# A change to a kernel

A Trainium2 kernel in raw Bass. Each change is traced through the code before it is run; then its result is given, and at the end why.

## The inputs

The reference program's inputs, by name, type and shape:

~~~text
x: float32 [2, 1024, 256]
ctx_1024: float32 [2, 77, 256]
g_xattn: float32 [2]
g_ffn: float32 [2]
L0_xattn_W: float32 [256, 256]
L0_xattn_b: float32 [256]
L0_ffn_ln1_g: float32 [256]
L0_ffn_ln1_b: float32 [256]
L0_ffn_w1: float32 [1024, 256]
L0_ffn_b1: float32 [1024]
L0_ffn_ln2_g: float32 [1024]
L0_ffn_ln2_b: float32 [1024]
L0_ffn_w2: float32 [256, 1024]
L0_ffn_b2: float32 [256]
L1_xattn_Wk1: float32 [256, 256]
L1_xattn_Wq1: float32 [256, 256]
L1_xattn_Wv1: float32 [256, 256]
L1_xattn_Wk2: float32 [256, 256]
L1_xattn_Wq2: float32 [256, 256]
L1_xattn_Wv2: float32 [256, 256]
L1_xattn_W1: float32 [256, 256]
L1_xattn_b1: float32 [256]
L1_xattn_W2: float32 [256, 256]
L1_xattn_b2: float32 [256]
L1_xattn_gamma: float32 [256]
L1_xattn_beta: float32 [256]
L1_ffn_Wg: float32 [256, 8]
L1_ffn_bg: float32 [8]
L1_ffn_W1: float32 [8, 256, 1024]
L1_ffn_b1: float32 [8, 1024]
L1_ffn_W2: float32 [8, 1024, 256]
L1_ffn_b2: float32 [8, 256]
~~~

## The kernel

This version passes the check below. Parts that the changes do not touch are left out, as marked.

~~~python
from contextlib import ExitStack
import concourse.bass as bass
from concourse import mybir
F32 = mybir.dt.float32
BF16 = mybir.dt.bfloat16
I32 = mybir.dt.int32
U32 = mybir.dt.uint32
ALU = mybir.AluOpType
ACT = mybir.ActivationFunctionType
X = mybir.AxisListType.X
P = 128
MAGIC = 1.5 * 2.0 ** 23
# ... lines 13 to 20 left out
):
    B, S, D = x.shape
    C = ctx_in.shape[1]
    H = w1.shape[0]
    E = Wg.shape[1]
    DC, HC = D // P, H // P
    NT = B * S // P
    TB = S // P
    G = 4
    GB = TB // G
# ... lines 31 to 37 left out
    assert D == 256 and S == 1024 and H == 1024 and TILES % U == 0 and TB == GB * G
    EW = 2 * DC * H + 2 * HC * D
    BLK = 1024
    EBLK = EW // 2 // BLK
    BITS = 3
    assert E <= 1 << BITS
    EARLY = 5
# ... lines 45 to 49 left out
    with ExitStack() as stack:
        def sem(name):
            return stack.enter_context(nc.semaphore(name))
# ... lines 53 to 55 left out
        def bank(k):
            return ps[:, k, :]
# ... lines 58 to 71 left out
        logits = keep("logits", [P, NT, E])
        Wg_s = keep("Wg_s", [P, DC, E])
        bg_s = keep("bg_s", [P, E])
        e2b_s = keep("e2b_s", [E, D])
        zero_col = keep("zero_col", [P, 1])
        def expert_w1(e, part):
            return EWS[:, e, part * DC * H:(part + 1) * DC * H].rearrange("p (c h) -> p c h", c=DC)
        def expert_w2(e):
            return EWS[:, e, 2 * DC * H:EW].rearrange("p (m a d) -> p m a d", m=HC, a=2)
        def block_parts(e, k):
# ... lines 82 to 84 left out
            return tuple(expert_w2(e)[:, m:m + HC // 2, part, :] for part in range(2))
# ... lines 86 to 181 left out
        first_v, then_v, nT_v, n_v, QmT_v, P_v, PT_v = carve(
            [GB * DC * G * P, GB * DC * G * P, DC * S, TB * D, DC * S, S, S])
        assert 2 * GB * DC * G * P >= 4 * H and 2 * GB * DC * G * P + DC * S + TB * D <= NG * G * D + NG * DC * G * P
        assert 2 * GB * DC * G * P <= EW // 2
        nT = nT_v.rearrange("p (c s) -> p c s", c=DC)
        QmT = QmT_v.rearrange("p (c s) -> p c s", c=DC)
        n3 = n_v.rearrange("p (t d) -> p t d", t=TB)
# ... lines 189 to 195 left out
        VP = sb3o("VP", [P, TB, DV])
        acc = sb3o("acc", [P, B, GB, G, D])
        s2raw = sb3o("s2raw", [P, B, GB, G, C])
        negmax = sb3o("negmax", [P, TB])
        rowsum = sb3o("rowsum", [P, TB])
        rowinv = sb3o("rowinv", [P, TB])
# ... lines 202 to 259 left out
        both = EWS[:, 0:2, :].rearrange("p e n -> p (e n)").bitcast(F32).rearrange(
            "p (t k d) -> p t k d", t=NT, k=K)
        stage_done, waited_alone = sem("stage_done"), sem("waited_alone")
        in_x = [sem(f"in_x{g}") for g in range(NG)]
        in_first, in_w12, in_w, in_gates = sem("in_first"), sem("in_w12"), sem("in_w"), sem("in_gates")
        in_vec, in_vec2, in_late = sem("in_vec"), sem("in_vec2"), sem("in_late")
        block_in = [sem("block_in0"), sem("block_in1")]
        block_high, block_split = sem("block_high"), sem("block_split")
        const_made, gates_made = sem("const_made"), sem("gates_made")
        su_psum, su_copied, su_abs, su_scale, su_rounded, su_tern = (sem(n) for n in (
            "su_psum", "su_copied", "su_abs", "su_scale", "su_rounded", "su_tern"))
        a_moments, a_rstd, a_h, a_hT = (sem(n) for n in ("a_moments", "a_rstd", "a_h", "a_hT"))
        a_shifted, a_probs, a_pT, a_total, a_relu, a_centred = (sem(n) for n in (
# ... lines 273 to 279 stand in the diff
            "f_scaled", "f_q", "f_qT_psum", "f_qT", "f_y"))
        c_moments, c_rstd, c_n, c_nT_psum, c_nT = (sem(n) for n in (
            "c_moments", "c_rstd", "c_n", "c_nT_psum", "c_nT"))
        c_qm_psum, c_qm, c_vp_psum, c_vp = (sem(n) for n in ("c_qm_psum", "c_qm", "c_vp_psum", "c_vp"))
        c_scores, c_max, c_exp, c_pT_psum, c_pT, c_att, c_acc = (sem(n) for n in (
            "c_scores", "c_max", "c_exp", "c_pT_psum", "c_pT", "c_att", "c_acc"))
        d_moments = [sem(f"d_moments{g}") for g in range(GB)]
        d_rstd = [sem(f"d_rstd{g}") for g in range(GB)]
        d_shift, d_exp, d_pT, d_norm2, d_nT, d_bias = (sem(n) for n in (
# ... lines 289 to 297 stand in the diff
        m_rows = [sem(f"m_rows{u}") for u in range(U)]
        m_out = [sem(f"m_out{u}") for u in range(U)]
# ... lines 300 to 306 stand in the diff
            eng.wait_ge(s, n)
            eng.sem_inc(waited_alone, 1)
        def stage_end(eng, n):
            eng.drain().then_inc(stage_done, 1)
            wait_alone(eng, stage_done, 5 * n)
        END_1, END_2, END_3, END_5 = 1, 2, 3, 4
        class Ring:
            def __init__(self, name, first, size, steps, groups):
                self.first, self.size, self.steps, self.groups = first, size, steps, groups
                self.full = [sem(f"{name}_full{k}") for k in range(size)]
                self.read = [sem(f"{name}_read{k}") for k in range(size)]
            def use(self, turn, g, what, half=0):
                use = turn * self.groups * sum(size for _, size in self.steps)
                for name, size in self.steps:
                    if name == what:
                        return use + g * size + half
                    use += self.groups * size
            def bank(self, *which):
                return bank(self.first + self.use(*which) % self.size)
            def wait(self, eng, *which):
                n = self.use(*which)
                eng.wait_ge(self.full[n % self.size], n // self.size + 1)
            def free(self, *which):
                return self.read[self.use(*which) % self.size]
            def fill(self, eng, *which):
                n = self.use(*which)
                if n >= self.size:
# ... lines 334 to 341 stand in the diff
            return ap.unsqueeze(1).to_broadcast([P, G, ap.shape[-1]])
        B2_BANKS = (4, 6, 0, 4)
        LATE = (E - 1 - EARLY) * EBLK
        SU_TRANSPOSED = {1: "W", 5: "Wq1", 6: "Wk1", 7: "Wq2", 8: "Wv1"}
        block = stack.enter_context(nc.Block())
        @block.sync
        def _(sp):
            def vec(dst, src, s):
                sp.dma_start(dst, src.partition_broadcast(P)).then_inc(s, 16)
            def mat(dst, src, s):
                sp.dma_start(dst, src.rearrange("(c p) n -> p c n", p=P)).then_inc(s, 16)
            def group_in(g):
                sp.dma_start(res[:, G * g:G * (g + 1), :], x_tiles[:, G * g:G * (g + 1), :]).then_inc(in_x[g], 16)
# ... lines 355 to 367 left out
            for name, src in (("Wq1", Wq1), ("Wk1", Wk1), ("Wq2", Wq2), ("Wv1", Wv1), ("Wk2", Wk2), ("Wv2", Wv2)):
                mat(raw[name], src, in_w)
# ... lines 370 to 374 left out
            for dst, src in ((F1_s, F1), (F2_s, F2), (Wg_s, Wg)):
                mat(dst[:], src, in_late)
            sp.dma_start(e2b_s[:], e2b).then_inc(in_late, 16)
            for dst, src in ((f2b_s, f2b), (gamma_s, gamma), (beta_s, beta), (bg_s, bg)):
                vec(dst[:], src, in_late)
# ... lines 380 to 409 left out
            def store_split(b, g):
                sp.wait_ge(d_lo, GB * b + g + 1)
                sp.dma_start(split_rows[(TB * b + G * g) * P:(TB * b + G * (g + 1)) * P, :].rearrange(
# ... lines 413 to 431 left out
            for n in range(NT // Z):
                sp.dma_start(both[:, Z * n:Z * (n + 1), :, :].rearrange("p j k d -> p j (k d)"),
                             choice_rows[n * Z * P * K:(n + 1) * Z * P * K, :].rearrange(
                                 "(j p k) d -> p j (k d)", p=P, k=K)).then_inc(z_in[n], 16)
            for n in range(NT // Z):
                sp.wait_ge(z_sum, n + 1)
                sp.dma_start(out_tiles[:, Z * n:Z * (n + 1), :], res[:, Z * n:Z * (n + 1), :]).then_inc(z_out, 16)
            sp.wait_ge(z_out, 16 * (NT // Z))
        @block.gpsimd
        def _(pool):
# ... lines 442 to 449 left out
            pool.affine_select(out=ident[:], in_=ident[:], compare_op=ALU.not_equal, fill=1.0,
                               base=0, pattern=[[-1, P]], channel_multiplier=1)
            pool.affine_select(out=ident16[:], in_=ident16[:], compare_op=ALU.not_equal, fill=1.0,
                               base=0, pattern=[[-1, P]], channel_multiplier=1)
            pool.affine_select(out=causal[:], in_=causal[:], compare_op=ALU.is_ge, fill=MASKED,
# ... lines 455 to 467 left out
            def a_add_b2(g):
                pool.wait_ge(a_centred, g + 1)
                r = res[:, G * g:G * (g + 1), :]
                pool.tensor_tensor(r, r, rows4(b2_s[:]), ALU.add).then_inc(a_b2, 1)
# ... lines 472 to 518 left out
            def split_late(first, end):
                for at in range(first, end):
                    n = EARLY + at // EBLK
                    split_block(n, ORDER[n], at % EBLK)
            def d_rsqrt(b, g, n):
                pool.wait_ge(d_moments[g], 4 * b + n + 1)
                rsqrt(rstd[:, GB + g, :], moments[:, GB + g, :, 1], 1.0, L1_EPS if n < 3 else LN_EPS,
                      minus_half[:], d_rstd[g])
            def add_bias(b, g):
                pool.wait_ge(d_nT, GB * b + g + 1)
                a = acc[:, b, g, :, :]
                pool.tensor_tensor(a, a, rows4(f2b_s[:]), ALU.add).then_inc(d_bias, 1)
            for b in range(B + 1):
                if 0 < b < B:
                    for g in range(GB):
                        c_rsqrt(b, g)
                if b == 0:
# ... lines 536 to 560 stand in the diff
            pool.iota(iota_e[:], pattern=[[1, E]], base=0, channel_multiplier=0,
                      allow_small_or_imprecise_dtypes=True)
            pool.iota(iota_p[:], pattern=[[1, P]], base=0, channel_multiplier=0,
                      allow_small_or_imprecise_dtypes=True)
            pool.iota(iota_j[:], pattern=[[1, TILES]], base=0, channel_multiplier=0,
                      allow_small_or_imprecise_dtypes=True)
            pool.iota(code_in[:], pattern=[[0, NT], [1, K]], base=1, channel_multiplier=K,
                      allow_small_or_imprecise_dtypes=True)
            pool.iota(code_tile[:], pattern=[[K * P, NT], [0, K]], base=0, channel_multiplier=0,
                      allow_small_or_imprecise_dtypes=True)
            pool.iota(pad_row[:], pattern=[[0, 1]], base=SLOTS + 1, channel_multiplier=1,
                      allow_small_or_imprecise_dtypes=True)
            pool.drain()
            pool.affine_select(out=strictly_lower[:], in_=strictly_lower[:], compare_op=ALU.is_gt, fill=0.0,
                               base=0, pattern=[[1, P]], channel_multiplier=-1)
            pool.drain().then_inc(r_const, 1)
# ... lines 577 to 606 left out
        def _(act):
# ... lines 608 to 622 left out
            def su_copy(n):
# ... lines 624 to 627 left out
                elif n in SU_TRANSPOSED:
                    act.activation(raw[SU_TRANSPOSED[n] + "T"].rearrange("p c d -> p (c d)"), at, ACT.Copy)
                elif n == 14:
# ... lines 631 to 634 left out
                elif n < 17:
# ... lines 636 to 640 left out
            def a_copy(g, what, dst, n, done):
                for c in range(n):
                    a_ring.wait(act, 0, g, what, c)
                    src = a_ring.bank(0, g, what, c)[0:dst(c).shape[0], :]
                    act.activation(dst(c), src.bitcast(BF16) if what == "qT" else src, ACT.Copy
                                   ).then_inc(a_ring.free(0, g, what, c), 1)
# ... lines 647 to 666 left out
            for g in range(NG):
                a_copy(g, "pT", lambda c: probsT[:, g, :], 1, a_pT)
            for n in range(7, 11):
                su_copy(n)
            for g in range(NG):
                act.wait_ge(a_total, g + 1)
                for h in range(2):
                    a_ring.wait(act, 0, g, "att", h)
                    for j in (2 * h, 2 * h + 1):
                        last = act.activation(h1[:, g, j, :],
                                              a_ring.bank(0, g, "att", h)[:, (j % 2) * D:(j % 2 + 1) * D],
                                              ACT.Relu, scale=total[:, g, j:j + 1])
                    last.then_inc(a_ring.free(0, g, "att", h), 1)
# ... lines 680 to 694 left out
            act.wait_ge(a_inverseT_psum, 1)
# ... lines 696 to 716 left out
            def c_copy_nT(b, g):
                act.wait_ge(c_nT_psum, GB * b + g + 1)
                for c in range(DC):
                    last = act.activation(nT[:, c, g * 512:(g + 1) * 512], bank(DC * g + c), ACT.Copy)
# ... lines 721 to 741 left out
            def c_copy_vp(b, i):
                act.wait_ge(c_vp_psum, TB * b + i + 1)
                act.activation(VP[:, i, :], bank((8 + i) % 5)[:, 0:DV], ACT.Copy).then_inc(c_vp, 1)
            def c_tile(b, i):
                L = (i + 1) * P
                act.wait_ge(c_max, TB * b + i + 1)
                if i:
                    act.wait_ge(c_pT_psum, TB * b + i)
                act.activation(Pr[:, 0:L], ps[:, 0:2, :].rearrange("p a n -> p (a n)")[:, 0:L], ACT.Exp,
                               bias=negmax[:, i:i + 1], accum_out=rowsum[:, i:i + 1]).then_inc(c_exp, 1)
                act.wait_ge(c_pT_psum, TB * b + i + 1)
                act.activation(PT[:, 0:L], ps[:, 2:4, :].rearrange("p a n -> p (a n)")[:, 0:L],
                               ACT.Copy).then_inc(c_pT, 1)
            def d_exponential(b, g):
                act.wait_ge(d_shift, GB * b + g + 1)
# ... lines 757 to 767 stand in the diff
            def d_copy_nT(b, g):
                d_copy(b, g, "nT", lambda c: ffT[:, g, c, :], DC, d_nT)
            def d_copy_pre(b, g):
                if b:
                    act.wait_ge(d_stored, 16 * GB * b)
                d_copy(b, g, "pre", lambda c: preT[:, g, c, :], DC, d_pre, bias=f1b_s)
            def d_copy_n4T(b, g):
                d_copy(b, g, "n4T", lambda c: ffT[:, g, c, :], DC, d_n4T)
            def d_relu_norm3(b, g):
                act.wait_ge(d_norm3, GB * b + g + 1)
                act.activation(acc[:, b, g, :, :], acc[:, b, g, :, :], ACT.Relu).then_inc(d_relu, 1)
            def d_high(b, g):
                act.wait_ge(d_n4, GB * b + g + 1)
                act.activation(split3[:, g, :, 0:D], acc[:, b, g, :, :], ACT.Copy).then_inc(d_hi, 1)
            for b in range(B):
                y = b - 1
                if y >= 0:
                    d_exponential(y, 0)
# ... lines 786 to 788 left out
                if y >= 0:
                    d_exponential(y, 1)
                    d_copy_pT(y, 0)
                c_copy_qm(b, 0)
                c_copy_qm(b, 1)
                if y >= 0:
                    d_copy_pT(y, 1)
                c_copy_qm(b, 2)
                c_copy_qm(b, 3)
                for i in range(TB):
                    c_copy_vp(b, i)
                for i in range(TB):
# ... lines 801 to 805 left out
                    if i < 2:
                        d_copy_nT(y, i)
                    elif i == 2:
                        d_copy_pre(y, 0)
                    elif i == 3:
                        d_copy_pre(y, 1)
                    elif i == 5:
                        d_relu_norm3(y, 0)
                    elif i == 6:
                        d_relu_norm3(y, 1)
                    elif i == 7:
                        d_high(y, 0)
                        d_high(y, 1)
                if y >= 0:
                    d_copy_n4T(y, 0)
                    d_copy_n4T(y, 1)
            def high_late(first, end):
# ... lines 823 to 836 stand in the diff
            act.wait_ge(r_cT_psum, 1)
            for n in range(NT // 4):
                last = act.activation(combineT[:, 4 * n:4 * n + 4, :].rearrange("e t p -> e (t p)"),
                                      ps[0:E, 4 + n, :], ACT.Copy)
            last.then_inc(r_cT, 1)
            for k in range(EBLK):
                high_block(E - 1, ORDER[E - 1], k)
            def hidden(j, v, e):
                act.wait_ge(m_hid_psum, j + 1)
                for m in range(HC):
                    last = act.activation(hid[:, v, m * P:(m + 1) * P],
                                          bank(2 + 2 * v + m // 4)[:, (m % 4) * P:(m % 4 + 1) * P],
                                          ACT.Gelu_apprx_tanh, bias=expert_b1[:, bass.ds(e * HC + m, 1)])
# ... lines 850 to 852 left out
            act.wait_ge(r_expert, 1)
# ... lines 854 to 860 left out
        def _(dve):
# ... lines 862 to 887 left out
            for g in range(NG):
                a_ring.wait(dve, 0, g, "scores")
# ... lines 890 to 894 left out
                dve.sem_inc(a_ring.free(0, g, "scores"), 1)
# ... lines 896 to 947 left out
            dve.tensor_tensor(inverse_parts[:, :, :, 2], cols(rest, 3), inverse_parts[:, :, :, 1], ALU.subtract
                              ).then_inc(a_inverse, 1)
# ... lines 950 to 986 left out
            def c_moments_of(b, g):
                group_moments(lambda j: res[:, TB * b + G * g + j, :], g, c_moments)
            def c_normalise(b, g):
                dve.wait_ge(c_rstd, GB * b + g + 1)
                normalise(lambda j: n3[:, G * g + j, :], lambda j: res[:, TB * b + G * g + j, :], g)
# ... lines 992 to 1011 left out
            def c_attended(b, i):
                g, j = i // G, i % G
                dve.wait_ge(c_att, TB * b + i + 1)
# ... lines 1015 to 1019 left out
                dve.tensor_scalar(s2raw[:, b, g, j, :], o[:, D:DV], rowinv[:, i:i + 1], None, ALU.mult
                                  ).then_inc(c_acc, 1)
            def c_tile(b, i):
                L = (i + 1) * P
                dve.wait_ge(c_scores, TB * b + i + 1)
# ... lines 1025 to 1028 left out
            def d_shift_scores(b, g):
                dve.drain()
                dve.tensor_reduce(top3[:, g, :], s2raw[:, b, g, :, :], X, ALU.max)
                dve.drain()
                dve.tensor_tensor(s2raw[:, b, g, :, :], s2raw[:, b, g, :, :], cols(top3[:, g, :], C),
                                  ALU.subtract).then_inc(d_shift, 1)
            def norm_start(b, g):
                group_moments(lambda j: acc[:, b, g, j, :], GB + g, d_moments[g])
                for j in range(G):
                    a = acc[:, b, g, j, :]
                    dve.scalar_tensor_tensor(a, a, moments[:, GB + g, j, 0:1], gamma_s[:],
                                             ALU.subtract, ALU.mult)
            def norm_end(b, g, n):
                dve.drain()
                dve.wait_ge(d_rstd[g], 4 * b + n + 1)
                for j in range(G):
                    a = acc[:, b, g, j, :]
# ... lines 1046 to 1053 stand in the diff
                dve.drain()
                dve.reciprocal(total3[:, g, :], total3[:, g, :])
                dve.drain()
                for h, at, read in halves(b, g, "att"):
                    for j in (2 * h, 2 * h + 1):
                        a = acc[:, b, g, j, :]
                        last = dve.scalar_tensor_tensor(a, at[:, (j % 2) * D:(j % 2 + 1) * D],
                                                        total3[:, g, j:j + 1], a, ALU.mult, ALU.add)
                    last.then_inc(read, 1)
                dve.drain()
            def d_norm1_to_norm2(b, g):
                norm_end(b, g, 0)
                d_attended(b, g)
                norm_start(b, g)
            def d_end_norm2(b, g):
                norm_end(b, g, 1)
                dve.drain().then_inc(d_norm2, 1)
            def d_leaky_relu(b, g):
                dve.wait_ge(d_pre, GB * b + g + 1)
                dve.scalar_tensor_tensor(ffT[:, g, :, :], preT[:, g, :, :], 0.2, preT[:, g, :, :],
                                         ALU.mult, ALU.max).then_inc(d_hT, 1)
            def d_fed_forward(b, g):
                dve.wait_ge(d_bias, GB * b + g + 1)
                for h, at, read in halves(b, g, "ff"):
                    a = acc[:, b, g, 2 * h:2 * h + 2, :].rearrange("p j d -> p (j d)")
                    dve.tensor_tensor(a, at, a, ALU.add).then_inc(read, 1)
                dve.drain()
                norm_start(b, g)
            def d_end_norm3(b, g):
                norm_end(b, g, 2)
                dve.drain().then_inc(d_norm3, 1)
            def d_to_stream(b, g):
                r = res[:, TB * b + G * g:TB * b + G * (g + 1), :]
                dve.wait_ge(d_relu, GB * b + g + 1)
                dve.scalar_tensor_tensor(r, acc[:, b, g, :, :], gates[:, 1:2], r, ALU.mult, ALU.add)
                dve.drain()
                group_moments(lambda j: res[:, TB * b + G * g + j, :], GB + g, d_moments[g])
            def d_norm4(b, g):
                dve.wait_ge(d_rstd[g], 4 * b + 4)
                normalise(lambda j: acc[:, b, g, j, :], lambda j: res[:, TB * b + G * g + j, :], GB + g)
                dve.drain().then_inc(d_n4, 1)
            def d_low(b, g):
                dve.wait_ge(d_hi, GB * b + g + 1)
# ... lines 1097 to 1107 stand in the diff
                    c_moments_of(b, 0)
                    c_moments_of(b, 1)
                if y >= 0:
                    d_shift_scores(y, 0)
                if b:
                    c_normalise(b, 0)
                    c_normalise(b, 1)
                if y >= 0:
                    d_shift_scores(y, 1)
                    norm_start(y, 0)
                    norm_start(y, 1)
                    d_norm1_to_norm2(y, 0)
                    d_norm1_to_norm2(y, 1)
                for i in range(TB):
# ... lines 1122 to 1124 left out
                    if i < 2:
                        d_end_norm2(y, i)
                    elif i == 3:
                        d_leaky_relu(y, 0)
                    elif i == 4:
                        d_leaky_relu(y, 1)
                        d_fed_forward(y, 0)
                    elif i == 5:
                        d_fed_forward(y, 1)
                        d_end_norm3(y, 0)
                    elif i == 6:
                        d_end_norm3(y, 1)
                        d_to_stream(y, 0)
                        d_to_stream(y, 1)
                    elif i == 7:
                        d_norm4(y, 0)
                        d_norm4(y, 1)
                c_attended(b, TB - 1)
                if y >= 0:
                    d_low(y, 0)
# ... lines 1145 to 1158 stand in the diff
            dve.tensor_tensor(pe_exp[:], logits[:], cols(gsum[:], E), ALU.subtract).then_inc(r_shift, 1)
            dve.wait_ge(r_exp, 1)
            dve.tensor_reduce(gsum[:], pe_exp[:], X, ALU.add)
            for t in range(NT):
                dve.max(gtop[:, t, :], pe_exp[:, t, :])
            dve.drain()
            for t in range(NT):
                dve.max_index(gidx[:, t, :], gtop[:, t, :], pe_exp[:, t, :])
            dve.tensor_reduce(denom[:], gtop[:, :, 0:K], X, ALU.add)
            dve.drain()
            dve.scalar_tensor_tensor(denom[:], gsum[:], 1e-8, denom[:], ALU.mult, ALU.add)
            dve.tensor_copy(gidx_f[:], gidx[:, :, 0:K])
            dve.drain()
            dve.reciprocal(denom[:], denom[:])
            dve.wait_ge(r_const, 1)
# ... lines 1174 to 1177 left out
            dve.tensor_tensor(count[:], onehot[:, :, 0, :], onehot[:, :, 1, :], ALU.add).then_inc(r_count, 1)
# ... lines 1179 to 1185 left out
            dve.wait_ge(r_prefix, 1)
# ... lines 1187 to 1220 left out
            dve.drain().then_inc(r_expert, 1)
# ... lines 1222 to 1237 left out
            for a, part in enumerate((code_in, code_tile)):
                dve.tensor_tensor(coded[:, :, a, :], hot_hi[:], cols(part[:].rearrange("p t k -> p (t k)"), TILES),
                                  ALU.mult)
            lo_flat = place_lo[:].rearrange("p t k -> p (t k)")
            for q in range(NTK // 8):
                if q >= 2:
                    dve.wait_ge(r_hot_used, q - 1)
                dve.tensor_tensor(hot_lo[:, q % 2, :, :], iota_p[:].unsqueeze(1).to_broadcast([P, 8, P]),
                                  cols(lo_flat[:, 8 * q:8 * q + 8], P), ALU.is_equal).then_inc(r_hot, 1)
            dve.wait_ge(r_code, 1)
# ... lines 1248 to 1329 left out
            for n in range(NT // Z):
                dve.wait_ge(z_in[n], 16)
                for k in range(K):
                    for t in range(Z * n, Z * (n + 1)):
# ... lines 1334 to 1338 left out
        def _(pe):
# ... lines 1340 to 1349 left out
            def su_step(n):
# ... lines 1351 to 1353 left out
                elif n == 14:
                    pe.wait_ge(su_copied, 14)
                elif n > 2:
# ... lines 1357 to 1362 left out
                elif n in SU_TRANSPOSED:
# ... lines 1364 to 1367 left out
                elif n == 2:
# ... lines 1369 to 1371 left out
                elif n == 3:
# ... lines 1373 to 1376 left out
                elif n == 4:
                    pe.wait_ge(su_abs, 1)
                    last = pe.matmul(at[:, 0:2], ones, w_abs, start=True, stop=True)
                elif n == 9:
                    last = pe.transpose(at[:, 0:E * HC + DC], bias_rows, ident[0:E * HC + DC, 0:E * HC + DC])
                elif n == 10:
# ... lines 1383 to 1386 left out
                elif n == 11:
# ... lines 1388 to 1390 left out
                elif n == 12:
# ... lines 1392 to 1394 left out
                elif n == 13:
# ... lines 1396 to 1398 left out
                elif n == 14:
# ... lines 1400 to 1402 left out
                elif n < 17:
# ... lines 1404 to 1420 left out
            for g in range(NG):
                pe.wait_ge(a_h, g + 1)
                for c in range(DC):
                    at, full = a_ring.fill(pe, 0, g, "hT", c)
                    for j in range(G):
                        last = pe.transpose(at[:, j * P:(j + 1) * P], h1[:, g, j, c * P:(c + 1) * P], ident[:])
                    last.then_inc(full, 1)
            pe.wait_ge(su_copied, 4)
            for g in range(NG):
                pe.wait_ge(a_hT, g + 1)
                at, full = a_ring.fill(pe, 0, g, "scores")
# ... lines 1432 to 1434 left out
                last.then_inc(full, 1)
# ... lines 1436 to 1439 left out
            for g in range(NG):
                pe.wait_ge(a_probs, g + 1)
                at, full = a_ring.fill(pe, 0, g, "pT")
                for j in range(G):
                    last = pe.transpose(at[0:C, j * P:(j + 1) * P], probs[:, g, j, :], ident[:])
                last.then_inc(full, 1)
            for n in range(7, 11):
                su_step(n)
            for g in range(NG):
                pe.wait_ge(a_pT, g + 1)
                for h in range(2):
                    at, full = a_ring.fill(pe, 0, g, "att", h)
# ... lines 1452 to 1454 left out
                    last.then_inc(full, 1)
            for n in range(11, 19):
                su_step(n)
            for g in range(NG):
                pe.wait_ge(a_q, g + 1)
                at, full = a_ring.fill(pe, 0, g, "qT")
# ... lines 1461 to 1464 left out
                last.then_inc(full, 1)
            pe.wait_ge(a_inverse, 1)
# ... lines 1467 to 1470 left out
            last.then_inc(a_inverseT_psum, 1)
# ... lines 1472 to 1516 left out
            def c_queries(b, g):
                pe.wait_ge(c_nT, GB * b + g + 1)
                if b and g == 0:
                    pe.wait_ge(c_acc, TB * b)
                for o in range(DC):
                    product(bank((4 + DC * g + o) % 5), lambda c: M1[:, c, o * P:(o + 1) * P],
                            lambda c: nT[:, c, g * 512:(g + 1) * 512]).then_inc(c_qm_psum, 1)
            def c_values(b, i):
                if 1 <= i <= 4:
                    pe.wait_ge(c_qm, DC * GB * b + i)
                elif i > 4:
                    pe.wait_ge(c_vp, TB * b + i - 4)
                product(bank((8 + i) % 5)[:, 0:DV], lambda c: nT[:, c, i * P:(i + 1) * P],
                        lambda c: WVA[:, b, c, :]).then_inc(c_vp_psum, 1)
            def c_score(b, i):
                L = (i + 1) * P
                for h in range((L + 511) // 512):
                    n = min(512, L - h * 512)
                    for c in range(DC):
                        last = pe.matmul(bank(h)[:, 0:n], QmT[:, c, i * P:(i + 1) * P],
                                         nT[:, c, h * 512:h * 512 + n], start=(c == 0),
# ... lines 1538 to 1540 left out
                                         start=False, stop=True)
                last.then_inc(c_scores, 1)
            def c_tile(b, i):
                pe.wait_ge(c_exp, TB * b + i + 1)
                for j in range(i + 1):
                    last = pe.transpose(bank(2 + j // 4)[:, (j % 4) * P:(j % 4 + 1) * P],
                                        Pr[:, j * P:(j + 1) * P], ident[:])
                last.then_inc(c_pT_psum, 1)
                if i + 1 < TB:
                    c_score(b, i + 1)
                pe.wait_ge(c_pT, TB * b + i + 1)
                if i:
                    pe.wait_ge(c_acc, TB * b + i)
                product(bank(4)[:, 0:DV], lambda j: PT[:, j * P:(j + 1) * P],
# ... lines 1555 to 1575 stand in the diff
                    last.then_inc(full, 1)
            def d_norm2T(b, g):
                pe.wait_ge(d_norm2, GB * b + g + 1)
                d_transposes(b, g, "nT")
# ... lines 1580 to 1592 stand in the diff
                    last.then_inc(full, 1)
            def d_norm4T(b, g):
                pe.wait_ge(d_n4, GB * b + g + 1)
# ... lines 1596 to 1602 stand in the diff
                last.then_inc(full, 1)
            for b in range(B):
                y = b - 1
                if b:
                    c_transposes(b, 0)
                    d_probsT(y, 0)
                    c_transposes(b, 1)
                c_queries(b, 0)
                if y >= 0:
                    d_probsT(y, 1)
                    d_attention(y, 0)
                c_queries(b, 1)
                for i in range(TB):
                    c_values(b, i)
                    if y >= 0 and i == 3:
                        d_attention(y, 1)
                pe.wait_ge(c_vp, TB * (b + 1))
                c_score(b, 0)
                for i in range(TB):
                    c_tile(b, i)
                    if y < 0:
                        continue
                    if i < 2:
                        d_norm2T(y, i)
                    elif i == 2:
                        d_first(y, 0)
                        d_first(y, 1)
                    elif i == 3:
                        d_second(y, 0)
                    elif i == 4:
                        d_second(y, 1)
                if y >= 0:
                    for g in range(GB):
# ... lines 1636 to 1644 stand in the diff
            flat_count = count[:].rearrange("p t e -> p (t e)")
            pe.matmul(bank(0)[:, 0:NT * E], strictly_lower[:], flat_count, start=True, stop=True)
            pe.matmul(bank(1)[:, 0:NT * E], ones5[:], flat_count, start=True, stop=True).then_inc(r_prefix, 1)
            pe.wait_ge(r_combine, 1)
            for t in range(NT):
                last = pe.transpose(ps[0:E, 4 + t // 4, (t % 4) * P:(t % 4 + 1) * P], combine[:, t, :], ident[:])
            last.then_inc(r_cT_psum, 1)
            pe.wait_ge(r_cT, 1)
            def second_biases(n):
                for j in range(4):
                    last = pe.matmul(bank(B2_BANKS[n] + j // 2)[:, (j % 2) * D:(j % 2 + 1) * D],
                                     combineT[:, 4 * n + j, :], e2b_s[:], start=True, stop=True)
                last.then_inc(r_b2, 1)
            second_biases(0)
            second_biases(1)
            for q in range(NTK // 8):
                pe.wait_ge(r_hot, q + 1)
# ... lines 1662 to 1666 left out
                last.then_inc(r_hot_used, 1)
                if q == NTK // 8 - 1:
                    pe.drain().then_inc(r_code, 1)
# ... lines 1670 to 1712 left out
            pe.wait_ge(r_expert, 1)
# ... lines 1714 to 1742 left out
def expert_w1_at(EWS, e, part, DC, H):
    mine = EWS[:, bass.ds(e, 1), :].rearrange("p o n -> p (o n)")
    return lambda c, m: mine[:, part * DC * H + c * H + m * P:part * DC * H + c * H + (m + 1) * P]
# ... lines 1746 to 1773 left out
~~~

## The check

Each version is built for the chip and then run in the instruction-level simulator with its race detector on. The run must end, and the outputs must be finite and agree with the reference within bounds. A version can fail by a data race, a semaphore race, a deadlock, NaN or inf, wrong values, a read of memory that it has not written, or a refusal by the build. The simulator fills memory that was never written with NaN and refuses most reads of bytes that still belong to an earlier tile.

## Change 1, to the kernel above

~~~diff
--- before.py
+++ after.py
@@ -273,7 +273,7 @@
             "a_shifted", "a_probs", "a_pT", "a_total", "a_relu", "a_centred"))
         a_rounded, a_q, a_qT, a_b2 = (sem(n) for n in ("a_rounded", "a_q", "a_qT", "a_b2"))
         in_b1, in_b1_rows, b1_high, b1_left = (sem(n) for n in ("in_b1", "in_b1_rows", "b1_high", "b1_left"))
-        a_inverse, a_inverseT_psum, a_inverseT = (sem(n) for n in ("a_inverse", "a_inverseT_psum", "a_inverseT"))
+        a_inverse, a_inverseT_psum = sem("a_inverse"), sem("a_inverseT_psum")
         f_hidden, f_gelu, f_mean, f_sq, f_rstd = (sem(n) for n in (
             "f_hidden", "f_gelu", "f_mean", "f_sq", "f_rstd"))
         f_scaled, f_q, f_qT_psum, f_qT, f_y = (sem(n) for n in (
@@ -289,9 +289,9 @@
             "d_shift", "d_exp", "d_pT", "d_norm2", "d_nT", "d_bias"))
         d_pre, d_hT, d_norm3, d_relu, d_n4, d_hi, d_lo, d_n4T, d_stored = (sem(n) for n in (
             "d_pre", "d_hT", "d_norm3", "d_relu", "d_n4", "d_hi", "d_lo", "d_n4T", "d_stored"))
-        r_const, r_exp, r_count, r_prefix, r_hot, r_hot_used, r_code, r_rows, r_expert = (
+        r_const, r_exp, r_count, r_prefix, r_hot, r_hot_used, r_code, r_expert = (
             sem(n) for n in ("r_const", "r_exp", "r_count", "r_prefix", "r_hot", "r_hot_used",
-                             "r_code", "r_rows", "r_expert"))
+                             "r_code", "r_expert"))
         r_shift, r_combine, r_cT_psum, r_cT, r_b2, r_b2_in = (sem(n) for n in (
             "r_shift", "r_combine", "r_cT_psum", "r_cT", "r_b2", "r_b2_in"))
         r_packed = sem("r_packed")
@@ -300,7 +300,7 @@
         m_src = sem("m_src")
         m_xT_psum, m_xT, m_hid_psum, m_hid, m_hid16, m_y_psum, m_y = (sem(n) for n in (
             "m_xT_psum", "m_xT", "m_hid_psum", "m_hid", "m_hid16", "m_y_psum", "m_y"))
-        Z = 2
+        Z = 4
         z_in = [sem(f"z_in{n}") for n in range(NT // Z)]
         z_sum, z_out = sem("z_sum"), sem("z_out")
         def wait_alone(eng, s, n):
@@ -334,8 +334,12 @@
                     eng.wait_ge(self.read[n % self.size], n // self.size)
                 return self.bank(*which), self.full[n % self.size]
         a_ring = Ring("a_ring", 0, 6, (("hT", 2), ("scores", 1), ("pT", 1), ("att", 2), ("qT", 1)), NG)
-        d_ring = Ring("d_ring", 5, 3, (("pT", 1), ("att", 2), ("nT", 2), ("pre", 2), ("ff", 2), ("n4T", 2),
-                                       ("logits", 1)), GB)
+        D_STEPS = (("pT", 1), ("att", 2), ("nT", 2), ("pre", 2), ("ff", 2), ("n4T", 2), ("logits", 1))
+        beside_ring, last_ring = Ring("beside", 5, 3, D_STEPS, GB), Ring("last", 0, 6, D_STEPS, GB)
+        def d_ring(b):
+            return beside_ring if b < B - 1 else last_ring
+        def d_turn(b):
+            return b if b < B - 1 else 0
         def cols(ap, n):
             return ap.unsqueeze(len(ap.shape)).to_broadcast(list(ap.shape) + [n])
         def rows4(ap):
@@ -536,25 +540,29 @@
                     for k in range(EBLK):
                         split_block(EARLY - 1, EARLY - 1, k)
                 else:
-                    last_turn = b == B
+                    y, last_turn = b - 1, b == B
                     for g in range(GB):
-                        d_rsqrt(b - 1, g, 0)
+                        d_rsqrt(y, g, 0)
                     if last_turn:
                         split_late(0, 2)
-                    d_rsqrt(b - 1, 0, 1)
+                        d_rsqrt(y, 0, 1)
+                        split_late(2, 3)
+                        add_bias(y, 0)
+                        d_rsqrt(y, 1, 1)
+                        split_late(3, 4)
+                        add_bias(y, 1)
+                    else:
+                        for g in range(GB):
+                            d_rsqrt(y, g, 1)
+                        for g in range(GB):
+                            add_bias(y, g)
+                    for g in range(GB):
+                        d_rsqrt(y, g, 2)
                     if last_turn:
-                        split_late(2, 4)
-                    d_rsqrt(b - 1, 1, 1)
-                    if last_turn:
-                        split_late(4, 5)
+                        split_late(4, 6)
                     for g in range(GB):
-                        add_bias(b - 1, g)
-                    if last_turn:
-                        split_late(5, 7)
-                    for n in range(2, 4):
-                        for g in range(GB):
-                            d_rsqrt(b - 1, g, n)
-            split_late(7, LATE)
+                        d_rsqrt(y, g, 3)
+            split_late(6, LATE)
             stage_end(pool, END_3)
             pool.memset(strictly_lower[:], 1.0)
             pool.memset(ones5[:], 1.0)
@@ -757,11 +765,11 @@
                 act.activation(s2raw[:, b, g, :, :], s2raw[:, b, g, :, :], ACT.Exp).then_inc(d_exp, 1)
             def d_copy(b, g, what, dst, n, done, **how):
                 for c in range(n):
-                    d_ring.wait(act, b, g, what, c)
-                    src = d_ring.bank(b, g, what, c)
+                    d_ring(b).wait(act, d_turn(b), g, what, c)
+                    src = d_ring(b).bank(d_turn(b), g, what, c)
                     bias = {"bias": how["bias"][:, c:c + 1]} if how else {}
                     act.activation(dst(c), src[0:dst(c).shape[0], :], ACT.Identity if how else ACT.Copy, **bias
-                                   ).then_inc(d_ring.free(b, g, what, c), 1)
+                                   ).then_inc(d_ring(b).free(d_turn(b), g, what, c), 1)
                 act.drain().then_inc(done, 1)
             def d_copy_pT(b, g):
                 d_copy(b, g, "pT", lambda c: p2T[:, g, :], 1, d_pT)
@@ -823,14 +831,24 @@
                 for at in range(first, end):
                     n = EARLY + at // EBLK
                     high_block(n, ORDER[n], at % EBLK)
-            for part in (d_exponential, d_copy_pT, d_copy_nT, d_copy_pre, d_relu_norm3, d_high, d_copy_n4T):
-                if part == d_copy_nT:
-                    act.wait_ge(c_acc, TB * B)
-                    high_late(0, 6)
-                elif part == d_relu_norm3:
-                    high_late(6, LATE)
+            y = B - 1
+            for part in (d_exponential, d_copy_pT):
                 for g in range(GB):
-                    part(B - 1, g)
+                    part(y, g)
+            act.wait_ge(c_acc, TB * B)
+            high_late(0, 4)
+            d_copy_nT(y, 0)
+            d_copy_pre(y, 0)
+            high_late(4, 5)
+            d_copy_nT(y, 1)
+            d_copy_pre(y, 1)
+            high_late(5, 6)
+            for g in range(GB):
+                d_relu_norm3(y, g)
+            high_late(6, LATE)
+            for g in range(GB):
+                d_high(y, g)
+                d_copy_n4T(y, g)
             stage_end(act, END_3)
             act.wait_ge(r_shift, 1)
             act.activation(pe_exp[:], pe_exp[:], ACT.Exp).then_inc(r_exp, 1)
@@ -1046,8 +1064,8 @@
                     dve.scalar_tensor_tensor(a, a, rstd[:, GB + g, j:j + 1], beta_s[:], ALU.mult, ALU.add)
             def halves(b, g, what):
                 for h in range(2):
-                    d_ring.wait(dve, b, g, what, h)
-                    yield h, d_ring.bank(b, g, what, h), d_ring.free(b, g, what, h)
+                    d_ring(b).wait(dve, d_turn(b), g, what, h)
+                    yield h, d_ring(b).bank(d_turn(b), g, what, h), d_ring(b).free(d_turn(b), g, what, h)
             def d_attended(b, g):
                 dve.wait_ge(d_exp, GB * b + g + 1)
                 dve.tensor_reduce(total3[:, g, :], s2raw[:, b, g, :, :], X, ALU.add)
@@ -1097,11 +1115,11 @@
                 dve.tensor_tensor(split3[:, g, :, D:2 * D], acc[:, b, g, :, :], split3[:, g, :, 0:D],
                                   ALU.subtract).then_inc(d_lo, 1)
             def d_logits(b, g):
-                d_ring.wait(dve, b, g, "logits")
+                d_ring(b).wait(dve, d_turn(b), g, "logits")
                 t = TB * b + G * g
                 dve.tensor_tensor(logits[:, t:t + G, :],
-                                  d_ring.bank(b, g, "logits")[:, 0:G * E].rearrange("p (j e) -> p j e", j=G),
-                                  rows4(bg_s[:]), ALU.add).then_inc(d_ring.free(b, g, "logits"), 1)
+                                  d_ring(b).bank(d_turn(b), g, "logits")[:, 0:G * E].rearrange("p (j e) -> p j e", j=G),
+                                  rows4(bg_s[:]), ALU.add).then_inc(d_ring(b).free(d_turn(b), g, "logits"), 1)
             for b in range(B):
                 y = b - 1
                 if b:
@@ -1145,14 +1163,28 @@
                     d_low(y, 1)
                     d_logits(y, 0)
                     d_logits(y, 1)
+            y = B - 1
             for g in range(GB):
-                d_shift_scores(B - 1, g)
+                d_shift_scores(y, g)
             for g in range(GB):
-                norm_start(B - 1, g)
-            for part in (d_norm1_to_norm2, d_end_norm2, d_leaky_relu, d_fed_forward, d_end_norm3, d_to_stream, d_norm4,
-                         d_low, d_logits):
-                for g in range(GB):
-                    part(B - 1, g)
+                norm_start(y, g)
+            for g in range(GB):
+                d_norm1_to_norm2(y, g)
+                d_end_norm2(y, g)
+            d_leaky_relu(y, 0)
+            d_fed_forward(y, 0)
+            d_leaky_relu(y, 1)
+            d_end_norm3(y, 0)
+            d_fed_forward(y, 1)
+            d_to_stream(y, 0)
+            d_end_norm3(y, 1)
+            d_norm4(y, 0)
+            d_to_stream(y, 1)
+            d_low(y, 0)
+            d_norm4(y, 1)
+            d_low(y, 1)
+            for g in range(GB):
+                d_logits(y, g)
             stage_end(dve, END_3)
             dve.tensor_reduce(gsum[:], logits[:], X, ALU.max)
             dve.drain()
@@ -1555,21 +1587,21 @@
                         lambda j: VP[:, j, :], i + 1).then_inc(c_att, 1)
             def d_transposes(b, g, what):
                 for c in range(DC):
-                    at, full = d_ring.fill(pe, b, g, what, c)
+                    at, full = d_ring(b).fill(pe, d_turn(b), g, what, c)
                     for j in range(G):
                         last = pe.transpose(at[:, j * P:(j + 1) * P], acc[:, b, g, j, c * P:(c + 1) * P],
                                             ident[:])
                     last.then_inc(full, 1)
             def d_probsT(b, g):
                 pe.wait_ge(d_exp, GB * b + g + 1)
-                at, full = d_ring.fill(pe, b, g, "pT")
+                at, full = d_ring(b).fill(pe, d_turn(b), g, "pT")
                 for j in range(G):
                     last = pe.transpose(at[0:C, j * P:(j + 1) * P], s2raw[:, b, g, j, :], ident[:])
                 last.then_inc(full, 1)
             def d_attention(b, g):
                 pe.wait_ge(d_pT, GB * b + g + 1)
                 for h in range(2):
-                    at, full = d_ring.fill(pe, b, g, "att", h)
+                    at, full = d_ring(b).fill(pe, d_turn(b), g, "att", h)
                     for j in (2 * h, 2 * h + 1):
                         last = pe.matmul(at[:, (j % 2) * D:(j % 2 + 1) * D], p2T[:, g, j * P:(j + 1) * P],
                                          V2[:, b, :], start=True, stop=True)
@@ -1580,13 +1612,13 @@
             def d_first(b, g):
                 pe.wait_ge(d_nT, GB * b + g + 1)
                 for o in range(DC):
-                    at, full = d_ring.fill(pe, b, g, "pre", o)
+                    at, full = d_ring(b).fill(pe, d_turn(b), g, "pre", o)
                     product(at, lambda c: F1_s[:, c, o * P:(o + 1) * P], lambda c: ffT[:, g, c, :]
                             ).then_inc(full, 1)
             def d_second(b, g):
                 pe.wait_ge(d_hT, GB * b + g + 1)
                 for h in range(2):
-                    at, full = d_ring.fill(pe, b, g, "ff", h)
+                    at, full = d_ring(b).fill(pe, d_turn(b), g, "ff", h)
                     for j in (2 * h, 2 * h + 1):
                         last = product(at[:, (j % 2) * D:(j % 2 + 1) * D],
                                        lambda c: ffT[:, g, c, j * P:(j + 1) * P], lambda c: F2_s[:, c, :])
@@ -1596,7 +1628,7 @@
                 d_transposes(b, g, "n4T")
             def d_gate_logits(b, g):
                 pe.wait_ge(d_n4T, GB * b + g + 1)
-                at, full = d_ring.fill(pe, b, g, "logits")
+                at, full = d_ring(b).fill(pe, d_turn(b), g, "logits")
                 for j in range(G):
                     last = product(at[:, j * E:(j + 1) * E], lambda c: ffT[:, g, c, j * P:(j + 1) * P],
                                    lambda c: Wg_s[:, c, :])
@@ -1636,9 +1668,20 @@
                         d_norm4T(y, g)
                     for g in range(GB):
                         d_gate_logits(y, g)
-            for part in (d_probsT, d_attention, d_norm2T, d_first, d_second, d_norm4T, d_gate_logits):
+            y = B - 1
+            for part in (d_probsT, d_attention):
                 for g in range(GB):
-                    part(B - 1, g)
+                    part(y, g)
+            d_norm2T(y, 0)
+            d_first(y, 0)
+            d_norm2T(y, 1)
+            d_second(y, 0)
+            d_first(y, 1)
+            d_second(y, 1)
+            for g in range(GB):
+                d_norm4T(y, g)
+            for g in range(GB):
+                d_gate_logits(y, g)
             stage_end(pe, END_3)
             pe.wait_ge(r_const, 1)
             pe.wait_ge(r_count, 1)
~~~

### Trace

1. The diff, in order.
 - Semaphores: drops `a_inverseT` and `r_rows`.
 - `Z` goes from 2 to 4: size of `z_in`, and the final load, sum and store groups.
 - `d_ring` becomes a function. `beside_ring` has banks 5..7 and serves b < B-1; `last_ring` has banks 0..5 and serves b = B-1, with turn 0.
 - Pool, last turn: order of `d_rsqrt`, `split_late`, `add_bias`.
 - ACT `d_copy`, DVE `halves` and `d_logits`, PE fills: ring accessor.
 - ACT, DVE and PE last turns: new interleaving of groups 0 and 1 over `acc`, `ffT`, `preT`, `split3`.

2. Constants. `combineT` is filled from `ps[0:E, 4 + n, :]` for n < NT//4, and `B2_BANKS` has four entries, so NT = 16. TB = 8, hence B = 2, G = 4, GB = 2. EW = 4096 + 4096 = 8192 and EBLK = 4. `E <= 8`; with E = 8, LATE = 2*4 = 8, which fits the printed `split_late(7, LATE)` of the old code.

3. Are the removed names still used? The printed lines use only `a_inverseT_psum`, and no printed line uses `r_rows`. The lines after `act.wait_ge(a_inverseT_psum, 1)` are left out, so this cannot be shown completely.

4. Semaphore budget. `last_ring` adds 12, two names go, and `z_in` shrinks from 8 to 4: net +6. The Trainium skill's overview gives 256 per core. The printed declarations sum to about 149 plus 2U, so exhaustion is not indicated, though reserved ones are unseen.

5. Z = 4: n runs 0..3. Loads cover `both[:, 4n:4n+4]` and rows from n*4*P*K, which tile 16 tiles exactly. The DVE loop waits `z_in[n]` 16 and walks `range(Z * n, Z * (n + 1))`; each load has its own semaphore, so 16 means that load has landed. The store waits `z_sum` n+1, and the last wait is 64, the sum of four stores. The increment of `z_sum` is in left-out lines. All printed ranges scale with Z.

6. Ring numbering for the last turn: pT 0,1; att 2..5; nT g0 6,7, g1 8,9; pre g0 10,11, g1 12,13; ff g0 14,15, g1 16,17; n4T 18..21; logits 22,23. PE now issues 6,7,10,11,8,9,14,15,12,13,16,17. Does out-of-number issue break the counts? Per slot (n mod 6): slot 0 gets 0,6,12,18; slot 1 gets 1,7,13,19; slot 2 gets 2,8,14,20; slot 3 gets 3,9,15,21; slot 4 gets 4,10,16,22; slot 5 gets 5,11,17,23. Each is ascending, so `full` value n//6+1 names the right fill. `read` increments alternate between ACT and DVE, but each next fill waits for n//6, so two never compete.

7. Bank hand-over into `last_ring`. Uses 0..5 have no read wait. Bank 0,1 held scores; PE `c_tile` has waited `c_exp` for tile 7, and that exponential follows the DVE maximum through `c_max`. Banks 2,3 held Pr transposes; PE waited `c_pT` 16. Bank 4 held the attended product read by DVE `c_attended(b, 7)`. PE writes it in `d_attention(1,1)` after `d_pT`, which rests on `d_exp`, on `d_shift`, issued after `dve.drain()` following `c_attended`. That closes bank 4.

8. Bank 5 belongs to both rings. The last turn 0 use of it is n4T 21 (21 mod 3 = 0), read by ACT; PE waited for that in `d_gate_logits(0, 1)` through `d_n4T`. The logits went to banks 6 and 7, outside `last_ring`. Turns: `beside_ring` sees only turn 0 and `last_ring` only turn 0.

9. Deadlock walk, start. Pool: rsqrt n=0 both, split 0,1, rsqrt(0,1), split 2, add_bias(0). DVE: norm1_to_norm2(0) gives `d_moments[0]` 6, end_norm2(0) needs rstd from rsqrt(0,1). ACT first does high 0..3. If two staging buffers recycle after a split, block 3 needs split 1, already ahead of any wait on ACT's nT copy. PE norm2T(0) then feeds copy_nT(0), which frees add_bias(0).

10. Middle. PE first(0) fills 10, needing `read[4]` 1 and 11 needing `read[5]` 1: DVE attended(1), which waits on nothing from first(0). ACT copy_pre(0), high 4 (split 2 done), copy_nT(1). PE norm2T(1) needs DVE end_norm2(1), needing Pool rsqrt(1,1), placed after add_bias(0). PE second(0), fill 14, needs `read[2]` 2: copy_nT(1). It also needs `d_hT` from leaky(0), which needs copy_pre(0). No cycle.

11. DVE fed_forward(0) needs ff0; leaky(1) needs copy_pre(1), which needs PE first(1) issued after second(0): satisfied. ff0's reads are not needed for first(1), whose slots 0,1 need only ACT's reads of 6,7. end_norm3(0) needs rsqrt(0,2), after add_bias(1), which needs copy_nT(1). fed_forward(1) needs second(1), whose `d_hT` came from leaky(1), and fill 16 needs ACT's read of 10.

12. End. Pool split 4,5 needs ACT high 5, placed before both relus; block 5 needs split 3. DVE to_stream(0), end_norm3(1), norm4(0) with rsqrt(0,3), to_stream(1). Only then does low(0) wait for `d_hi`, behind ACT high 6,7 (splits 4,5 done). If block 7 needed split 6, Pool's rsqrt(1,3) has its moments from to_stream(1), so it also proceeds. d_high(1) needs norm4(1), which follows low(0), served by d_high(0) issued earlier. PE norm4T(0), (1) follow `d_n4`. All engines reach the end.

13. Data hazards. Could add_bias(0) change `acc` under PE's transposes? `d_nT` 3 comes from ACT after both copies of group 0. Is `split3` written over a live `preT`, if they alias? d_high(0) follows relu(1), which waited `d_norm3`, after leaky(1). The guard `act.wait_ge(d_stored, 32)` remains before each pre copy. ACT's n4T copy overwrites `ffT` group 0 after PE's second(0), which completes ahead of the transposes.

14. DVE neighbours: the Trainium skill's vector page warns that back-to-back reads of fresh results can be stale. end_norm2(0) directly follows norm_start(0), but `norm_end` opens with `dve.drain()`. end_norm3(0) opens with it too. norm4(g) waits for `d_rstd`, built on that group's moments, and `res` was drained before the moments. low(0) follows drained norm4(0). Each holds.

15. EWS placement: late high and split writes move no earlier than before relative to the D parts, and `c_acc` 16 still precedes high 0. Block addresses are left out.

16. Weighing: no fault is found. The riskiest new access is PE's write of bank 4 in `last_ring`, closed by the chain of `d_shift`, `d_exp` and `d_pT`. Remaining doubt lies in left-out uses of the removed names and in the semaphore count. The forecast is that the version passes.

Verdict before the run: it passes the check (chance of passing: 86 in 100).

### Result

The version passed the check.

## Why change 1 passed

A near version deadlocked:

~~~text
DeadlockException: Deadlock detected!
simulate(): machine quiescent with 14 timeline(s) still parked — deadlock:
  Core 0: DVE waits for ACT, ACT waits for SP, SP waits for PL, PL waits for DVE.
  The program has branches, so an instruction said to be still to come may never run.
  Core 0: DVE is stuck at I-3007 (TensorScalarPtr, kernel.py:1102): d_relu (Sem184) is 2 and must be >= 3. ACT I-1295 (Activation, kernel.py:783) would add 1, but comes 2 instructions after I-1291, where ACT is stuck; 1 more instruction would add to it.
~~~

From that version to this one:

~~~diff
--- before.py
+++ after.py
@@ -557,8 +557,11 @@
                         for g in range(GB):
                             add_bias(y, g)
-                    for n in range(2, 4):
-                        for g in range(GB):
-                            d_rsqrt(y, g, n)
-            split_late(4, LATE)
+                    for g in range(GB):
+                        d_rsqrt(y, g, 2)
+                    if last_turn:
+                        split_late(4, 6)
+                    for g in range(GB):
+                        d_rsqrt(y, g, 3)
+            split_late(6, LATE)
             stage_end(pool, END_3)
             pool.memset(strictly_lower[:], 1.0)
@@ -840,7 +843,8 @@
             d_copy_nT(y, 1)
             d_copy_pre(y, 1)
-            high_late(5, LATE)
+            high_late(5, 6)
             for g in range(GB):
                 d_relu_norm3(y, g)
+            high_late(6, LATE)
             for g in range(GB):
                 d_high(y, g)
~~~

The easiest place to break was the loop over the staged expert blocks in the last turn. ACT's high copies wait for SP's loads, SP's loads wait for Pool's splits, and Pool's `d_rsqrt(y, g, 3)` waits for moments that DVE produces in `d_to_stream`, behind `d_relu`.

The near version had ACT run `high_late(5, LATE)` before `d_relu_norm3`, while Pool ran both n = 3 rsqrts before `split_late(4, LATE)`. Its message gives exactly that ring: DVE waits for ACT, ACT for SP, SP for PL, PL for DVE, with `d_relu` at 2 and needed at 3 (GB*b + g + 1 for b = 1, g = 0). ACT stood two instructions before the relu. That is likely the copy of late block 6, whose load would need split 4 if two blocks are staged. SP's wait is not printed.

This version cuts the ring twice. Pool runs `split_late(4, 6)` ahead of `d_rsqrt(y, g, 3)`, and ACT runs only `high_late(5, 6)` before the relus, with `high_late(6, LATE)` after them. Splits 4 and 5 need high copies 4 and 5, both ahead of the relus. By the printed order either cut alone would open this ring; neither alone was run. The rule, that a queue stops behind an unmet wait, comes from the code and the message.

The trace in hindsight. The forecast was right. Step 12 decided it: high 5 ahead of both relus, splits 4 and 5 ahead of the n = 3 rsqrts, high 6 and 7 after the relus. It took the staging depth as a supposition, since SP's loads and the block copies are left out.

Step 6 is false where it says "`read` increments alternate between ACT and DVE". Slot 0 holds uses 0, 6, 12 and 18, all read by ACT, and slot 4 holds 4, 10, 16 and 22, read by DVE, ACT, DVE, DVE. The ascending fills and their read waits still order them.

Steps 3, 4, 5 and 15 rested partly on left-out lines. The pass settles, for this check, the removed names, the semaphore count and the `z_sum` increments. It settles nothing about a chip.

To carry over. When staged block copies are interleaved with a dependent chain over several queues, check for each block that the split freeing its buffer is not queued behind a wait that needs work queued after that block's copy.
